# A change to a kernel

A Trainium2 kernel in raw Bass. Each change is traced through the code before it is run; then its result is given, and at the end why.

## The inputs

From the reference program:

~~~python
kernel_name = 'mk_conv_seq_d2_conv_nchw1024_d26d3c'
~~~

The reference program's inputs, by name, type and shape:

~~~text
x: float32 [2, 1024, 64, 64]
L0_conv_w1: float32 [256, 1024, 1, 1]
L0_conv_g1: float32 [256]
L0_conv_b1: float32 [256]
L0_conv_m1: float32 [256]
L0_conv_v1: float32 [256]
L0_conv_w_off: float32 [18, 256, 3, 3]
L0_conv_b_off: float32 [18]
L0_conv_w2: float32 [256, 256, 3, 3]
L0_conv_g2: float32 [256]
L0_conv_b2: float32 [256]
L0_conv_m2: float32 [256]
L0_conv_v2: float32 [256]
L0_conv_w3: float32 [1024, 256, 1, 1]
L0_conv_g3: float32 [1024]
L0_conv_b3: float32 [1024]
L0_conv_m3: float32 [1024]
L0_conv_v3: float32 [1024]
L1_conv_Wt: float32 [512, 1024]
L1_conv_Wp: float32 [512, 1024]
L1_conv_Wg: float32 [512, 1024]
L1_conv_Wz: float32 [1024, 512]
L1_conv_gn_w: float32 [1024]
L1_conv_gn_b: float32 [1024]
~~~

## The kernel

This version passes the check below. Parts that the changes do not touch are left out, as marked.

~~~python
import concourse.bass as bass
from concourse import mybir
from contextlib import ExitStack
import math
fp32 = mybir.dt.float32
f32r = mybir.dt.float32r
i32 = mybir.dt.int32
ALU = mybir.AluOpType
ACT = mybir.ActivationFunctionType
AX = mybir.AxisListType
IMGS, CIN, CMID, SIDE, CP = 2, 1024, 256, 64, 512
PIX = SIDE * SIDE
NPX = 512
CHUNKS = PIX // NPX
ROWS = NPX // SIDE
TILES = NPX // 128
KIN, KMID, KCP = CIN // 128, CMID // 128, CP // 128
TAPS = 9
# ... lines 19 to 26 left out
WZ_COLS = KCP * CIN
# ... lines 28 to 43 left out
ONE = 1
class Stage:
    def __init__(self, nc, ctx, tag):
        self.nc, self.ctx, self.tag = nc, ctx, tag
        self.used, self.from_zero = [], []
        ctx.callback(self.clear)
    def block(self):
        engines = (self.nc.sync, self.nc.scalar, self.nc.vector, self.nc.gpsimd, self.nc.tensor)
        for i, sem in enumerate(self.used):
            engines[i % len(engines)].sem_inc(sem, ONE)
        self.nc.all_engine_barrier()
        return self.ctx.enter_context(self.nc.Block())
    def clear(self):
        self.nc.clear_and_free_semaphores(self.used + self.from_zero)
        self.nc.all_engine_barrier()
    def sb(self, name, shape, dt=fp32):
        return self.ctx.enter_context(self.nc.sbuf_tensor(f"{self.tag}_{name}", shape, dt))
    def sbs(self, name, n, shape, dt=fp32):
        return [self.sb(f"{name}{i}", shape, dt) for i in range(n)]
    def banks(self, name, n):
        return [self.ctx.enter_context(self.nc.psum_tensor(f"{self.tag}_{name}{i}", [128, NPX], fp32)) for i in range(n)]
    def sem(self, name):
        self.used.append(self.nc.alloc_semaphore(f"{self.tag}_{name}"))
        return self.used[-1]
    def zero_sem(self, name):
        self.from_zero.append(self.nc.alloc_semaphore(f"{self.tag}_{name}"))
        return self.from_zero[-1]
    def sems(self, name, n):
        return [self.sem(f"{name}{i}") for i in range(n)]
def skewed(eng, step):
    step((0, 0, 0), None)
    with eng.Fori(0, CHUNKS // 2 - 1) as j:
        step((2 * j + 1, j, 1), (2 * j, j, 0))
        step((2 * j + 2, j + 1, 0), (2 * j + 1, j, 1))
    step((CHUNKS - 1, CHUNKS // 2 - 1, 1), (CHUNKS - 2, CHUNKS // 2 - 1, 0))
    step(None, (CHUNKS - 1, CHUNKS // 2 - 1, 1))
# ... lines 80 to 95 left out
def stage_front(nc, d):
    with ExitStack() as ctx:
# ... lines 98 to 124 left out
        FLF = s.sb("flf", [128, PIX // 128, NOFF])
# ... lines 126 to 140 left out
        x_in, xh_done, xl_done, x_used = s.sems("x_in", 4), s.sems("xh_done", 4), s.sems("xl_done", 4), s.sems("x_used", 4)
# ... lines 142 to 151 left out
        def store_patches(eng, img, n, b, dy):
            patch = d["patch"][img].rearrange("(a b) c -> b a c", b=PAD)
            for row in range(2):
                for dx in range(2):
                    c = 256 * (2 * dy + dx)
                    dst = patch[1 - dx:1 - dx + SIDE, bass.DynSlice(n * ROWS + (row + 1 - dy), TILES, 2), c:c + 256]
                    eng.dma_start(dst, PXS[b][SIDE * row:SIDE * row + SIDE, :, :]).then_inc(px_out[b], 16)
        def tables(eng, e, img, chain, count):
# ... lines 160 to 179 left out
            fy, fx = (FLF[:].rearrange("p t (k c) -> p t k c", c=2)[:, :, :, c] for c in range(2))
# ... lines 181 to 186 left out
        block = s.block()
        @block.sync
        def _(sp):
# ... lines 190 to 207 left out
            def load(img, n):
                for q in range(4):
                    sp.wait_ge(xl_done[q], ONE + n + CHUNKS * img)
                    sp.dma_start(XIN[q][:], x_v[img][:, 2 * q:2 * q + 2, bass.ds(n * NPX, NPX)]).then_inc(x_in[q], 16)
            def store(img, n, b):
                sp.wait_ge(px_act, ONE + n + (CHUNKS * img + 1))
                sp.wait_ge(px_dve, ONE + n + (CHUNKS * img + 1))
                store_patches(sp, img, n, b, 0)
# ... lines 216 to 237 left out
        def _(pool):
            nc.gpsimd.memset(ZERO, 0.0).then_inc(zero_set, 1)
            def load(i, b):
                pool.dma_start(PRF[b][:], d["wpack"][:, bass.ds(i * PREP, PREP)]).then_inc(prep_in[b], 16)
# ... lines 242 to 270 left out
        def _(act):
# ... lines 272 to 279 left out
            for img in range(IMGS):
                def step(cur, prev):
# ... lines 282 to 287 left out
                    if prev is not None:
                        n, _, b = prev
                        m = n + CHUNKS * img
                        act.wait_ge(x_used[3], ONE + m + 1)
                        for k in range(KMID):
                            nc.scalar.activation(O1[b][:, k, :], ACC[b][k][:], ACT.Relu,
                                                 bias=BI1[:, k:k + 1], scale=SC1[:, k:k + 1]).then_inc(o1_done, 1)
# ... lines 295 to 303 left out
                        nc.scalar.activation(PXS[b][:, 0:2, :], TR[0][:].rearrange("p (t c) -> p t c", t=2), ACT.Copy).then_inc(px_act, 1)
# ... lines 305 to 310 left out
                with act.Fori(0, CHUNKS // 2) as j:
                    for b in range(2):
# ... lines 313 to 315 left out
                        nc.scalar.activation(Y[1][:], YP[b][0:OFFM, :].rearrange("p (r c) -> p r c", c=SIDE), ACT.Copy).then_inc(y_done, 1)
        @block.vector
        def _(v):
# ... lines 319 to 329 left out
            nc.vector.tensor_tensor(SC1[:], SC1[:], BN1[:, 0, :], ALU.mult).then_inc(dve_chain, 1)
            v.wait_ge(dve_chain, ONE + 6)
            nc.vector.tensor_tensor(BI1[:], SC1[:], BN1[:, 2, :], ALU.mult).then_inc(dve_chain, 1)
# ... lines 333 to 338 left out
            for img in range(IMGS):
                def step(cur, prev):
                    if cur is not None:
                        n = cur[0]
                        for q in range(4):
                            v.wait_ge(xh_done[q], ONE + n + (CHUNKS * img + 1))
                            nc.vector.tensor_tensor(XL[q][:], XIN[q][:], XH[q][:].bitcast(fp32), ALU.subtract).then_inc(xl_done[q], 1)
                    if prev is not None:
                        n, _, b = prev
                        m = n + CHUNKS * img
                        for k in range(KMID):
                            v.wait_ge(o1h_done, ONE + m * 2 + (k + 1))
                            nc.vector.tensor_tensor(O1L[:, k, bass.ds(n * ROWS + 1, ROWS), 1:1 + SIDE],
                                                    O1[b][:, k, :].rearrange("p (r c) -> p r c", c=SIDE),
                                                    O1H[:, k, bass.ds(n * ROWS + 1, ROWS), 1:1 + SIDE].bitcast(fp32),
                                                    ALU.subtract).then_inc(o1l_done, 1)
                        v.wait_ge(tr_done, ONE + m * 2 + 2)
                        v.wait_ge(px_out[b], ONE + prev[1] * 128 + 128 * (CHUNKS // 2) * img)
                        nc.vector.tensor_copy(PXS[b][:, 2:4, :], TR[1][:].rearrange("p (t c) -> p t c", t=2)).then_inc(px_dve, 1)
# ... lines 358 to 367 left out
        def _(pe):
# ... lines 369 to 371 left out
            for img in range(IMGS):
                def transposes(prev):
                    n, _, b = prev
# ... lines 375 to 384 left out
                def step(cur, prev):
                    if cur is not None:
                        n, _, b = cur
                        for q in range(4):
                            pe.wait_ge(xl_done[q], ONE + n + (CHUNKS * img + 1))
                            for kk in range(2):
                                k = 2 * q + kk
                                for m in range(KMID):
                                    at = k * CMID + 128 * m
                                    last = product(nc, ACC[b][m][:], W1H[:, at:at + 128], W1L[:, at:at + 128],
                                                   XH[q][:, kk, :], XL[q][:, kk, :], k == 0, k == KIN - 1)
                            last.then_inc(x_used[q], 1)
                            if q == 1 and prev is not None:
                                transposes(prev)
                    else:
                        transposes(prev)
                skewed(pe, step)
                def off_step(cur, prev):
                    if cur is not None:
                        n, _, b = cur
                        pe.wait_ge(o1l_done, ONE + 2 * CHUNKS * (img + 1))
                        for i in range(6):
                            k, dy = i // 3, i % 3
                            rows = bass.ds(n * ROWS + dy, ROWS)
# ... lines 409 to 411 left out
                    if prev is not None:
# ... lines 413 to 417 left out
                            for dx in range(3):
                                last = nc.tensor.matmul(OP[:, t * NOFF:(t + 1) * NOFF],
                                                        Y[dx][:].rearrange("p r c -> p (r c)")[:, 128 * t:128 * t + 128],
                                                        SEL[:, dx, :], start=(dx == 0), stop=(dx == 2))
# ... lines 422 to 441 stand in the diff
    def load_weights(self, sp):
# ... lines 443 to 450 stand in the diff
        sp.wait_ge(self.v_done, ONE + n * KCP + KCP)
        self.load_t(sp, n + 1)
    def store(self, sp, n, m):
        sp.wait_ge(self.zs_done, ONE + n * KIN + m + 1)
        sp.dma_start(self.d["z"][self.img][bass.ds(n, 1), :, m, :].rearrange("a p n -> p (a n)"), self.ZS[m % 2][:]).then_inc(self.z_out[m % 2], 16)
    def wait_stores(self, sp):
        sp.wait_ge(self.ag_done, ONE + 1)
        sp.dma_start(self.d["zag"][self.img], self.ZAG[:]).then_inc(self.ag_out, 16)
# ... lines 459 to 473 stand in the diff
    def act_high(self, act, n, k, b):
        act.wait_ge(self.v_done, ONE + n * KCP + k + 1)
        self.nc.scalar.activation(self.YH[b][:, k, :], self.UB[k % 2][:], ACT.Identity, bias=self.COEF[:, 0:1]).then_inc(self.yh_done, 1)
    def dve_y(self, v, n, b=0):
        nc = self.nc
# ... lines 479 to 485 stand in the diff
    def dve_low(self, v, n, k, b):
        v.wait_ge(self.yh_done, ONE + n * KCP + k + 1)
        self.nc.vector.scalar_tensor_tensor(out=self.YL[b][:, k, :], in0=self.UB[k % 2][:], scalar=self.COEF[:, 0:1],
                                            in1=self.YH[b][:, k, :].bitcast(fp32), op0=ALU.add, op1=ALU.subtract).then_inc(self.yl_done, 1)
    def pe_start(self, pe):
        pe.wait_ge(self.w_in, ONE + 32)
    def pe_tile(self, pe, n, m, b=0):
        pe.wait_ge(self.yl_done, ONE + n * KCP + KCP)
        pe.wait_ge(self.zs_done, ONE + n * KIN + max(m - self.nb + 1, 0))
        for k in range(KCP):
            at = k * CIN + 128 * m
# ... lines 497 to 579 stand in the diff
        nc.vector.tensor_tensor(self.DEV[:], self.AG[:, 0:1], self.MU[:], ALU.subtract).then_inc(self.chain, 1)
        v.wait_ge(self.chain, ONE + 3)
        nc.vector.tensor_tensor(self.DEV[:], self.DEV[:], self.DEV[:], ALU.mult).then_inc(self.chain, 1)
        v.wait_ge(self.chain, ONE + 4)
        nc.vector.tensor_tensor(self.DEV[:], self.DEV[:], self.AG[:, 1:2], ALU.add).then_inc(self.chain, 1)
# ... lines 585 to 587 left out
        nc.vector.tensor_scalar(self.FA[:], self.GN[:, 0, :], self.RS[:], None, ALU.mult).then_inc(self.chain, 1)
        v.wait_ge(self.chain, ONE + 7)
        nc.vector.tensor_scalar(self.FB[:], self.FA[:], self.MU[:], None, ALU.mult).then_inc(self.chain, 1)
# ... lines 591 to 602 stand in the diff
        self.nc.scalar.activation(self.STD[:], self.PM[:, 1:2], ACT.Sqrt, scale=1.0 / 128, bias=self.EPSC[:]).then_inc(self.std_done, 1)
        act.wait_ge(self.ready, ONE + 1)
    def load(self, sp, n, g):
        b, per = g % 2, self.per
        sp.wait_ge(self.sum_done, ONE + n * KIN + max(g - 1, 0) * per)
        for dst, src, got in ((self.Z, "z", self.z_in), (self.X, "x1", self.x_in)):
            sp.dma_start(dst[b][:], self.d[src][self.img][bass.ds(n, 1), :, g * per:(g + 1) * per, :].rearrange("a p k n -> p (a k) n")).then_inc(got[b], 16)
    def dve(self, v, n, m):
        g, i = m // self.per, m % self.per
        b, uses = g % 2, 16 * self.groups // 2
        v.wait_ge(self.z_in[b], ONE + n * uses + 16 * (g // 2 + 1))
        v.wait_ge(self.x_in[b], ONE + n * uses + 16 * (g // 2 + 1))
        v.wait_ge(self.out_done[b], ONE + n * uses + 16 * (g // 2))
        self.nc.vector.scalar_tensor_tensor(out=self.O[b][:, i, :], in0=self.Z[b][:, i, :], scalar=self.FA[:, m:m + 1], in1=self.X[b][:, i, :],
                                            op0=ALU.mult, op1=ALU.add).then_inc(self.sum_done, 1)
    def act(self, act, n, m):
        g, i = m // self.per, m % self.per
        o = self.O[g % 2][:, i, :]
        act.wait_ge(self.sum_done, ONE + n * KIN + m + 1)
        self.nc.scalar.activation(o, o, ACT.Identity, bias=self.FB[:, m:m + 1]).then_inc(self.o_done, 1)
    def store(self, sp, n, g):
        per = self.per
        sp.wait_ge(self.o_done, ONE + n * KIN + (g + 1) * per)
        sp.dma_start(self.out_v[:, g * per:(g + 1) * per, bass.ds(n * NPX, NPX)], self.O[g % 2][:]).then_inc(self.out_done[g % 2], 16)
# ... lines 627 to 665 stand in the diff
        TILE_COLS = KIN * 128
        WH, WL = s.sb("wh", [128, WL1_COLS], f32r), s.sb("wl", [128, WL1_COLS], f32r)
        XS = s.sbs("xs", 2, [128, KIN // 2, NPX])
        XH, XL = s.sbs("xh", 2, [128, KIN, NPX], f32r), s.sbs("xl", 2, [128, KIN, NPX], f32r)
        GS, TS = s.sbs("gs", 2, [128, NPX]), s.sbs("ts", 2, [128, NPX])
        PG, JUNK = s.sb("pg", [128, NPX]), s.sb("junk", [128, NPX])
        GSUM = s.sb("gsum", [128, KCP])
        SUMS = s.sb("sums", [128, 3, KCP])
        TOT, COEF, ONES = s.sb("tot", [128, 3]), s.sb("coef", [128, 3]), s.sb("ones", [128, 128])
        NBK = 6
        OB = s.banks("ob", NBK)
        f = FinWork(nc, s, d, fin_img, 1) if fin_img is not None else None
        PT = s.banks("pt", 1)[0]
        w_in, ones_in = s.sems("w_in", 3 * KCP), s.sem("ones_in")
        x_in, xh_done, xl_done = s.sems("x_in", 2), s.sem("xh_done"), s.sem("xl_done")
        mm_done = s.sem("mm_done")
        g_done, pg_done, ppg_done, t_done, t_out = s.sem("g_done"), s.sem("pg_done"), s.sem("ppg_done"), s.sem("t_done"), s.sems("t_out", 2)
        gsum_done, sums_set = s.sem("gsum_done"), s.sem("sums_set")
        tot_done, totp_done, coef_done, coef_out = s.sem("tot_done"), s.sem("totp_done"), s.sem("coef_done"), s.sem("coef_out")
        block = s.block()
        @block.sync
        def _(sp):
            def load_x(n, q):
                sp.wait_ge(xl_done, ONE + n * 2 + max(q - 1, 0))
                sp.dma_start(XS[q][:], d["x1"][img][bass.ds(n, 1), :, 4 * q:4 * q + 4, :].rearrange("a p k n -> p (a k) n")).then_inc(x_in[q], 16)
            def store_t(n, o):
                sp.wait_ge(t_done, ONE + n * KCP + o + 1)
# ... lines 693 to 705 stand in the diff
                        load_x(cur[0], q)
                if prev is not None:
                    n = prev[0]
                    if f:
                        f.load(sp, n, 0)
                    for o in range(KCP):
                        for m in (2 * o, 2 * o + 1):
                            if f:
                                if m + 1 < KIN:
                                    f.load(sp, n, m + 1)
                                f.store(sp, n, m)
                        store_t(n, o)
            skewed(sp, step)
            sp.wait_ge(coef_done, ONE + 1)
            sp.dma_start(d["coef"][img], COEF[:]).then_inc(coef_out, 16)
            for b in range(2):
                sp.wait_ge(t_out[b], ONE + 16 * KCP * CHUNKS // 2)
            sp.wait_ge(coef_out, ONE + 16)
            if f:
# ... lines 725 to 732 stand in the diff
                    for q in range(2):
                        act.wait_ge(x_in[q], ONE + n * 16 + 16)
# ... lines 735 to 740 stand in the diff
                        act.wait_ge(gsum_done, ONE + n * KCP + max(o - 1, 0))
                        nc.scalar.activation(GS[o % 2][:], OB[(3 * o) % NBK][:], ACT.Copy,
                                             accum_out=GSUM[:, o:o + 1]).then_inc(g_done, 1)
                        if f:
                            f.act(act, n, 2 * o)
                            f.act(act, n, 2 * o + 1)
                        act.wait_ge(mm_done, ONE + n * (3 * KCP) + 3 * o + 3)
                        act.wait_ge(t_out[o % 2], ONE + n * (16 * KCP // 2) + 16 * (o // 2))
                        nc.scalar.activation(TS[o % 2][:], OB[(3 * o + 2) % NBK][:], ACT.Copy).then_inc(t_done, 1)
            skewed(act, step)
        @block.vector
# ... lines 752 to 759 stand in the diff
                    for q in range(2):
                        v.wait_ge(xh_done, ONE + n * 2 + q + 1)
                        nc.vector.tensor_tensor(XL[b][:, 4 * q:4 * q + 4, :], XS[q][:], XH[b][:, 4 * q:4 * q + 4, :].bitcast(fp32),
# ... lines 763 to 768 stand in the diff
                        v.wait_ge(ppg_done, ONE + n * KCP + o)
                        nc.vector.tensor_tensor(SUMS[:, 0, o:o + 1], SUMS[:, 0, o:o + 1], GSUM[:, o:o + 1], ALU.add).then_inc(gsum_done, 1)
                        P = OB[(3 * o + 1) % NBK]
                        nc.vector.tensor_tensor_reduce(out=PG[:], in0=P[:], in1=GS[o % 2][:], scale=1.0, scalar=SUMS[:, 1, o:o + 1], op0=ALU.mult,
                                                       op1=ALU.add, accum_out=SUMS[:, 1, o:o + 1]).then_inc(pg_done, 1)
# ... lines 774 to 777 left out
                        nc.vector.tensor_tensor_reduce(out=JUNK[:], in0=P[:], in1=PG[:], scale=1.0, scalar=SUMS[:, 2, o:o + 1], op0=ALU.mult,
                                                       op1=ALU.add, accum_out=SUMS[:, 2, o:o + 1]).then_inc(ppg_done, 1)
            skewed(v, step)
            v.wait_ge(gsum_done, ONE + CHUNKS * KCP)
            v.wait_ge(ppg_done, ONE + CHUNKS * KCP)
            nc.vector.reduce_sum(TOT[:], SUMS[:], AX.X).then_inc(tot_done, 1)
            v.wait_ge(totp_done, ONE + 1)
            for i in range(3):
                ins = nc.vector.tensor_scalar(COEF[:, i:i + 1], PT[:, i:i + 1], ALPHA2[i], None, ALU.mult)
# ... lines 787 to 794 stand in the diff
                    if o == 0:
                        pe.wait_ge(xl_done, ONE + n * 2 + 2)
                    done, kind = (g_done, ppg_done, t_done)[o % 3], o // 3
                    pe.wait_ge(done, ONE + n * KCP + max(kind - 1, 0))
                    for k in range(KIN):
                        at = o * TILE_COLS + 128 * k
# ... lines 801 to 807 stand in the diff
            pe.wait_ge(tot_done, ONE + 1)
            nc.tensor.matmul(PT[:, 0:3], ONES[:], TOT[:], start=True, stop=True).then_inc(totp_done, 1)
def stage_gather(nc, d, tag, img, z_img, GSLOTS):
    with ExitStack() as ctx:
        s = Stage(nc, ctx, tag)
        W2H, W2L = s.sb("w2h", [128, W2_COLS], f32r), s.sb("w2l", [128, W2_COLS], f32r)
        W3H, W3L = s.sb("w3h", [128, W3_COLS], f32r), s.sb("w3l", [128, W3_COLS], f32r)
        G = s.sbs("g", GSLOTS, [128, 4, CMID])
        S = s.sbs("s", SSLOTS, [128, CMID])
        STH, STL = s.sbs("sth", 3, [128, NPX], f32r), s.sbs("stl", 3, [128, NPX], f32r)
        O2H, O2L = s.sb("o2h", [128, KMID, NPX], f32r), s.sb("o2l", [128, KMID, NPX], f32r)
        XR = s.sbs("xr", XSLOTS, [128, NPX])
        IDX = s.sbs("idx", 2, [128, TILES * TAPS], i32)
        WTS = s.sbs("wts", 2, [128, 4, TILES * TAPS])
# ... lines 822 to 827 left out
        ACC, TR, OB = s.banks("acc", KMID), s.banks("tr", 3), s.banks("ob", 2)
        consts_in, eps_set, std_done, bn_chain = s.sem("consts_in"), s.sem("eps_set"), s.sem("std_done"), s.sem("bn_chain")
        w2_in, w3_in = s.sems("w2_in", len(W2_GROUPS)), s.sem("w3_in")
        tab_in = s.sems("tab_in", 2)
        g_in, g_used = [s.zero_sem(f"g_in{i}") for i in range(GSLOTS)], s.sems("g_used", GSLOTS)
        c0_done, corner_done = s.sem("c0_done"), s.sem("corner_done")
        tr_done, sth_done, stl_done, blk_done = s.sem("tr_done"), s.sem("sth_done"), s.sem("stl_done"), s.sem("blk_done")
        o2_done, o2h_done, o2l_done = s.sem("o2_done"), s.sem("o2h_done"), s.sem("o2l_done")
        w3_done, xr_in, xr_done, x1_done, x1_out = s.sem("w3_done"), s.sems("xr_in", XSLOTS), s.sem("xr_done"), s.sem("x1_done"), s.sems("x1_out", XSLOTS)
        consts = [(IDENT[:], d["ident"]), (BN2[:], d["bn2"]), (BN3[:], d["bn3"])]
        z = ZWork(nc, s, d, z_img, 1, 1) if z_img is not None else None
        O2 = z.UB if z else s.sbs("o2", KMID, [128, NPX])
        x_v = d["x"].rearrange("i (k p) n -> i k p n", p=128)[img]
        x1_v = d["x1"][img]
        block = s.block()
        @block.sync
        def _(sp):
            def load_tables(n, b, j):
# ... lines 846 to 848 left out
                sp.dma_start(IDX[b][:], d["idx"][img][bass.ds(n, 1)].rearrange("a p n -> p (a n)")).then_inc(tab_in[b], 16)
                sp.dma_start(WTS[b][:], d["wts"][img][bass.ds(n, 1)].rearrange("a p c n -> p (a c) n")).then_inc(tab_in[b], 16)
            def load_x(n, m, first):
                if not first:
                    sp.wait_ge(x1_out[m % XSLOTS], ONE + n * (16 * KIN // XSLOTS) + 16 * (m // XSLOTS))
                sp.dma_start(XR[m % XSLOTS][:], x_v[m][:, bass.ds(n * NPX, NPX)]).then_inc(xr_in[m % XSLOTS], 16)
            load_tables(0, 0, None)
            for dst, src in consts:
                sp.dma_start(dst, src).then_inc(consts_in, 16)
# ... lines 858 to 860 left out
            for i, t in enumerate(W2_GROUPS):
                at = slice(t * KMID * CMID, (W2_GROUPS + (TAPS,))[i + 1] * KMID * CMID)
                for w, src in ((W2H, d["wsplit"][0]), (W2L, d["wsplit"][1])):
                    sp.dma_start(w[:, at].bitcast(fp32), src[:, W2_AT:W2_AT + W2_COLS][:, at]).then_inc(w2_in[i], 16)
# ... lines 865 to 870 left out
            def step(cur, last):
# ... lines 872 to 879 left out
                for m in range(KIN):
                    if last is not None:
                        wait_apart(sp, x1_done, ONE + last * KIN + m + 1, tab_in[0], 32)
                        sp.dma_start(x1_v[bass.ds(last, 1), :, m, :].rearrange("a p n -> p (a n)"), XR[m % XSLOTS][:]).then_inc(x1_out[m % XSLOTS], 16)
# ... lines 884 to 896 left out
        def _(pool):
            with pool.Fori(0, CHUNKS // 2) as j:
                for b in range(2):
                    n = j * 2 + b
                    wait_apart(pool, tab_in[b], ONE + j * 32 + 32, tab_in[0], 32)
                    for u in range(UNITS):
                        t, i = u // TILES, u % TILES
                        wait_apart(pool, g_used[u % GSLOTS], ONE + n * (UNITS // GSLOTS) + u // GSLOTS, tab_in[0], 32)
                        pool.indirect_dma_start(G[u % GSLOTS][:].rearrange("p a c -> p (a c)"), None, d["patch"][img],
                                                bass.IndirectOffsetOnAxis(ap=IDX[b][:, i * TAPS + t:i * TAPS + t + 1], axis=0)
                                                ).then_inc(g_in[u % GSLOTS], 16)
        @block.scalar
        def _(act):
# ... lines 910 to 912 left out
            nc.scalar.activation(ST3[:], BN3[:, 3, :], ACT.Sqrt, bias=EPSC[:]).then_inc(std_done, 1)
            act.wait_ge(bn_chain, ONE + 6)
            def step(cur, last):
                n, prev = None if cur is None else cur[0], last is not None
                if n is not None:
                    W = WTS[cur[2]]
# ... lines 919 to 923 left out
                for t in range(TAPS):
                    if n is not None:
                        for i in range(TILES):
                            u = t * TILES + i
                            act.wait_ge(g_in[u % GSLOTS], n * (16 * UNITS // GSLOTS) + 16 * (u // GSLOTS + 1))
                            nc.scalar.activation(S[u % SSLOTS][:], G[u % GSLOTS][:, 0, :], ACT.Copy,
                                                 scale=W[:, 0, i * TAPS + t:i * TAPS + t + 1]).then_inc(c0_done, 1)
# ... lines 931 to 958 left out
        def _(v):
# ... lines 960 to 965 left out
            nc.vector.tensor_tensor(SC3[:], SC3[:], BN3[:, 0, :], ALU.mult).then_inc(bn_chain, 1)
            v.wait_ge(bn_chain, ONE + 2)
            nc.vector.tensor_tensor(BI2[:], SC2[:], BN2[:, 2, :], ALU.mult).then_inc(bn_chain, 1)
            nc.vector.tensor_tensor(BI3[:], SC3[:], BN3[:, 2, :], ALU.mult).then_inc(bn_chain, 1)
# ... lines 970 to 972 left out
            def step(cur, last):
                n, prev = None if cur is None else cur[0], last is not None
                if n is not None:
                    W = WTS[cur[2]]
# ... lines 977 to 979 left out
                for t in range(TAPS):
                    if prev:
                        for m in W3_TILES.get(t - 1, ()):
                            v.wait_ge(w3_done, ONE + last * KIN + m + 1)
                            v.wait_ge(xr_in[m % XSLOTS], ONE + last * (16 * KIN // XSLOTS) + 16 * (m // XSLOTS + 1))
                            nc.vector.scalar_tensor_tensor(out=XR[m % XSLOTS][:], in0=OB[m % 2][:], scalar=SC3[:, m:m + 1], in1=XR[m % XSLOTS][:],
                                                           op0=ALU.mult, op1=ALU.add).then_inc(xr_done, 1)
# ... lines 987 to 1019 left out
        def _(pe):
            pe.wait_ge(consts_in, ONE + 16 * len(consts))
            def step(cur, last):
                n, prev = None if cur is None else cur[0], last is not None
                for t in range(TAPS):
# ... lines 1025 to 1033 left out
                    if t and z and n is not None:
                        if t == 1 and not prev:
                            z.pe_start(pe)
                        z.pe_tile(pe, n, t - 1)
                    if n is not None:
                        for u in range(t * TILES, (t + 1) * TILES):
                            pe.wait_ge(g_used[u % GSLOTS], ONE + n * (UNITS // GSLOTS) + (u // GSLOTS + 1))
                        for k in range(KMID):
                            b = t * KMID + k
                            if not (isinstance(n, int) and n == 0 and b < 3):
# ... lines 1044 to 1064 left out
            overlapped(pe, step)
def build(nc, d):
# ... lines 1067 to 1072 left out
    d["x1"] = [dram(f"x1_{i}", [CHUNKS, 128, KIN, NPX]) for i in range(IMGS)]
    d["t"] = [dram(f"t{i}", [CHUNKS, 128, KCP, NPX]) for i in range(IMGS)]
    d["z"] = [dram(f"z{i}", [CHUNKS, 128, KIN, NPX]) for i in range(IMGS)]
    d["coef"] = [dram(f"coef{i}", [128, 3]) for i in range(IMGS)]
    d["zag"] = [dram(f"zag{i}", [128, 2]) for i in range(IMGS)]
    stage_front(nc, d)
    stage_gather(nc, d, "ga", 0, None, 18)
# ... lines 1080 to 1087 stand in the diff
    from concourse.bass_utils import run_bass_kernel_spmd as run
    nc = bacc.Bacc("TRN2", target_bir_lowering=False, num_devices=1)
    g = {k: np.ascontiguousarray(v) for k, v in inputs.items()}
    F = np.float32
# ... lines 1092 to 1110 left out
    arrays = {
# ... lines 1112 to 1115 left out
        "bn3": chan(*[g[f"L0_conv_{c}3"] for c in "gbmv"]), "gn": chan(g["L1_conv_gn_w"], g["L1_conv_gn_b"]),
# ... lines 1117 to 1123 left out
~~~

## The check

Each version is built for the chip and then run in the instruction-level simulator with its race detector on. The run must end, and the outputs must be finite and agree with the reference within bounds. A version can fail by a data race, a semaphore race, a deadlock, NaN or inf, wrong values, a read of memory that it has not written, or a refusal by the build. The simulator fills memory that was never written with NaN and refuses most reads of bytes that still belong to an earlier tile.

## Change 1, to the kernel above

~~~diff
--- before.py
+++ after.py
@@ -422,20 +422,23 @@
                         last.then_inc(op_done, 1)
                 skewed(pe, off_step)
 class ZWork:
-    def __init__(self, nc, s, d, img, banks, bufs):
-        self.nc, self.d, self.img = nc, d, img
+    def __init__(self, nc, s, d, img, banks, bufs, keep=False):
+        self.nc, self.d, self.img, self.keep = nc, d, img, keep
         self.WZH, self.WZL = s.sb("wzh", [128, WZ_COLS], f32r), s.sb("wzl", [128, WZ_COLS], f32r)
         self.bufs = bufs
-        self.TB = s.sbs("tb", bufs, [128, KCP, NPX])
+        self.TB = s.sb("tb", [128, KCP, NPX])
         self.UB = s.sbs("ub", 2, [128, NPX])
         self.YH, self.YL = s.sbs("yh", bufs, [128, KCP, NPX], f32r), s.sbs("yl", bufs, [128, KCP, NPX], f32r)
-        self.ZS = s.sbs("zs", 2, [128, NPX])
+        if keep:
+            self.ZALL = s.sb("zall", [128, CHUNKS * KIN, NPX])
+        else:
+            self.ZS = s.sbs("zs", 2, [128, NPX])
         self.ZST = s.sb("zst", [128, CHUNKS * KIN, 6])
         self.COEF = s.sb("coef", [128, 3])
         self.ZAG = s.sb("zag", [128, 2])
         self.ZB = s.banks("zb", banks)
         self.nb = banks
-        self.w_in, self.coef_in, self.t_in = s.sem("zw_in"), s.sem("coef_in"), s.sems("t_in", bufs)
+        self.w_in, self.coef_in, self.t_in = s.sem("zw_in"), s.sem("coef_in"), s.sem("t_in")
         self.u_done, self.v_done, self.yh_done, self.yl_done = s.sem("u_done"), s.sem("v_done"), s.sem("yh_done"), s.sem("yl_done")
         self.z_done, self.zs_done, self.st_done = s.sem("z_done"), s.sem("zs_done"), s.sem("st_done")
         self.z_out, self.ag_done, self.ag_out = s.sems("z_out", 2), s.sem("ag_done"), s.sem("ag_out")
@@ -443,8 +446,8 @@
         for i, w in enumerate((self.WZH, self.WZL)):
             sp.dma_start(w[:].bitcast(fp32), self.d["wsplit"][i][:, WZ_AT:WZ_AT + WZ_COLS]).then_inc(self.w_in, 16)
         sp.dma_start(self.COEF[:], self.d["coef"][self.img]).then_inc(self.coef_in, 16)
-    def load_t(self, sp, n, b=0):
-        sp.dma_start(self.TB[b][:], self.d["t"][self.img][bass.ds(n, 1)].rearrange("a p k n -> p (a k) n")).then_inc(self.t_in[b], 16)
+    def load_t(self, sp, n):
+        sp.dma_start(self.TB[:], self.d["t"][self.img][bass.ds(n, 1)].rearrange("a p k n -> p (a k) n")).then_inc(self.t_in, 16)
     def load_t_next(self, sp, n):
         if isinstance(n, int) and n == CHUNKS - 1:
             return
@@ -459,15 +462,15 @@
         for b in range(2):
             sp.wait_ge(self.z_out[b], ONE + 16 * KIN * CHUNKS // 2)
         sp.wait_ge(self.ag_out, ONE + 16)
-    def act_y(self, act, n, h=None, b=0):
+    def act_y(self, act, n, b=0):
         nc = self.nc
         act.wait_ge(self.coef_in, ONE + 16)
-        act.wait_ge(self.t_in[b], ONE + (n if h is None else h) * 16 + 16)
+        act.wait_ge(self.t_in, ONE + n * 16 + 16)
         if self.bufs == 1:
             act.wait_ge(self.z_done, ONE + n * KIN)
         for k in range(KCP):
             act.wait_ge(self.yl_done, ONE + n * KCP + max(k - 1, 0))
-            nc.scalar.activation(self.UB[k % 2][:], self.TB[b][:, k, :], ACT.Identity, bias=self.COEF[:, 1:2], scale=self.COEF[:, 2:3]).then_inc(self.u_done, 1)
+            nc.scalar.activation(self.UB[k % 2][:], self.TB[:, k, :], ACT.Identity, bias=self.COEF[:, 1:2], scale=self.COEF[:, 2:3]).then_inc(self.u_done, 1)
             if k:
                 self.act_high(act, n, k - 1, b)
         self.act_high(act, n, KCP - 1, b)
@@ -479,7 +482,7 @@
         v.wait_ge(self.coef_in, ONE + 16)
         for k in range(KCP):
             v.wait_ge(self.u_done, ONE + n * KCP + k + 1)
-            nc.vector.tensor_tensor(self.UB[k % 2][:], self.UB[k % 2][:], self.TB[b][:, k, :], ALU.mult).then_inc(self.v_done, 1)
+            nc.vector.tensor_tensor(self.UB[k % 2][:], self.UB[k % 2][:], self.TB[:, k, :], ALU.mult).then_inc(self.v_done, 1)
             if k:
                 self.dve_low(v, n, k - 1, b)
         self.dve_low(v, n, KCP - 1, b)
@@ -497,83 +500,50 @@
             ins = product(self.nc, self.ZB[m % self.nb][:], self.WZH[:, at:at + 128], self.WZL[:, at:at + 128],
                           self.YH[b][:, k, :], self.YL[b][:, k, :], k == 0, k == KCP - 1)
         ins.then_inc(self.z_done, 1)
+    def zs(self, n, m):
+        if self.keep:
+            return self.ZALL[:, bass.ds(n * KIN + m, 1), :].rearrange("p a n -> p (a n)")
+        return self.ZS[m % 2][:]
     def act_store(self, act, n, m):
         act.wait_ge(self.z_done, ONE + n * KIN + m + 1)
-        act.wait_ge(self.z_out[m % 2], ONE + n * (16 * KIN // 2) + 16 * (m // 2))
-        act.wait_ge(self.st_done, ONE + n * KIN + max(m - 1, 0))
-        self.nc.scalar.activation(self.ZS[m % 2][:], self.ZB[m % self.nb][:], ACT.Copy).then_inc(self.zs_done, 1)
+        if not self.keep:
+            act.wait_ge(self.z_out[m % 2], ONE + n * (16 * KIN // 2) + 16 * (m // 2))
+            act.wait_ge(self.st_done, ONE + n * KIN + max(m - 1, 0))
+        self.nc.scalar.activation(self.zs(n, m), self.ZB[m % self.nb][:], ACT.Copy).then_inc(self.zs_done, 1)
     def dve_stats(self, v, n, m):
         v.wait_ge(self.zs_done, ONE + n * KIN + m + 1)
-        self.nc.vector.bn_stats(self.ZST[:, bass.ds(n * KIN + m, 1), :].rearrange("p a s -> p (a s)"), self.ZS[m % 2][:]).then_inc(self.st_done, 1)
+        self.nc.vector.bn_stats(self.ZST[:, bass.ds(n * KIN + m, 1), :].rearrange("p a s -> p (a s)"), self.zs(n, m)).then_inc(self.st_done, 1)
     def dve_finish(self, v):
         v.wait_ge(self.st_done, ONE + CHUNKS * KIN)
         self.nc.vector.bn_aggr(self.ZAG[:], self.ZST[:]).then_inc(self.ag_done, 1)
-def stage_z(nc, d, tag, img):
-    with ExitStack() as ctx:
-        s = Stage(nc, ctx, tag)
-        z = ZWork(nc, s, d, img, 4, 2)
-        block = s.block()
-        @block.sync
-        def _(sp):
-            z.load_t(sp, 0, 0)
-            z.load_weights(sp)
-            def step(cur, prev):
-                if cur is not None and not (isinstance(cur[0], int) and cur[0] == 0):
-                    n, h, b = cur
-                    sp.wait_ge(z.v_done, ONE + n * KCP - KCP)
-                    z.load_t(sp, n, b)
-                if prev is not None:
-                    for m in range(KIN):
-                        z.store(sp, prev[0], m)
-            skewed(sp, step)
-            z.wait_stores(sp)
-        @block.scalar
-        def _(act):
-            def step(cur, prev):
-                if cur is not None:
-                    z.act_y(act, *cur)
-                if prev is not None:
-                    for m in range(KIN):
-                        z.act_store(act, prev[0], m)
-            skewed(act, step)
-        @block.vector
-        def _(v):
-            def step(cur, prev):
-                if cur is not None:
-                    z.dve_y(v, cur[0], cur[2])
-                if prev is not None:
-                    for m in range(KIN):
-                        z.dve_stats(v, prev[0], m)
-            skewed(v, step)
-            z.dve_finish(v)
-        @block.tensor
-        def _(pe):
-            z.pe_start(pe)
-            with pe.Fori(0, CHUNKS // 2) as j:
-                for b in range(2):
-                    for m in range(KIN):
-                        z.pe_tile(pe, j * 2 + b, m, b)
 class FinWork:
-    def __init__(self, nc, s, d, img, per):
-        self.nc, self.d, self.img, self.per, self.groups = nc, d, img, per, KIN // per
-        self.Z, self.X, self.O = (s.sbs(x, 2, [128, per, NPX]) for x in ("fz", "fx", "fo"))
-        self.GN, self.AG, self.ONES = s.sb("gn", [128, 2, KIN]), s.sb("ag", [128, 2]), s.sb("fones", [128, 128])
+    def __init__(self, nc, s, d, img, per, kept=None):
+        self.nc, self.d, self.img, self.per, self.groups, self.kept = nc, d, img, per, KIN // per, kept
+        if kept:
+            self.X = [w[:].bitcast(fp32)[:, i * per * NPX:(i + 1) * per * NPX].rearrange("p (k n) -> p k n", n=NPX)
+                      for w in (kept.WZH, kept.WZL) for i in range(WZ_COLS // (per * NPX))]
+        else:
+            self.Z, self.X, self.O = (s.sbs(x, 2, [128, per, NPX]) for x in ("fz", "fx", "fo"))
+        self.GN, self.ONES = s.sb("gn", [128, 2, KIN]), s.sb("fones", [128, 128])
+        self.AG = kept.ZAG if kept else s.sb("ag", [128, 2])
+        self.c_count = 32 if kept else 48
         self.FA, self.FB = s.sb("fa", [128, KIN]), s.sb("fb", [128, KIN])
         self.MU, self.DEV, self.STD, self.RS = s.sb("mu", [128, 1]), s.sb("dev", [128, 1]), s.sb("std", [128, 1]), s.sb("rs", [128, 1])
         self.EPSC = s.sb("feps", [128, 1])
         self.PM = s.banks("pm", 1)[0]
         self.c_in, self.chain, self.mu_done, self.var_done = s.sem("fc_in"), s.sem("f_chain"), s.sem("f_mu"), s.sem("f_var")
         self.std_done, self.ready = s.sem("f_std"), s.sem("f_ready")
-        self.z_in, self.x_in, self.sum_done, self.o_done, self.out_done = s.sems("fz_in", 2), s.sems("fx_in", 2), s.sem("f_sum"), s.sem("f_o"), s.sems("f_out", 2)
+        self.z_in, self.x_in, self.sum_done, self.o_done, self.out_done = s.sems("fz_in", 2), s.sems("fx_in", len(self.X)), s.sem("f_sum"), s.sem("f_o"), s.sems("f_out", 2)
         self.out_v = d["out"].rearrange("i (k p) n -> i p k n", p=128)[img]
     def start_sp(self, sp):
         sp.dma_start(self.GN[:], self.d["gn"]).then_inc(self.c_in, 16)
-        sp.dma_start(self.AG[:], self.d["zag"][self.img]).then_inc(self.c_in, 16)
+        if not self.kept:
+            sp.dma_start(self.AG[:], self.d["zag"][self.img]).then_inc(self.c_in, 16)
         sp.dma_start(self.ONES[:], self.d["ones"]).then_inc(self.c_in, 16)
     def start_dve(self, v):
         nc = self.nc
         nc.vector.memset(self.EPSC[:], EPS).then_inc(self.chain, 1)
-        v.wait_ge(self.c_in, ONE + 48)
+        v.wait_ge(self.c_in, ONE + self.c_count)
         v.wait_ge(self.mu_done, ONE + 1)
         nc.vector.tensor_scalar(self.MU[:], self.PM[:, 0:1], 1.0 / 128, None, ALU.mult).then_inc(self.chain, 1)
         v.wait_ge(self.chain, ONE + 2)
@@ -591,12 +561,14 @@
         v.wait_ge(self.chain, ONE + 8)
         nc.vector.tensor_tensor(self.FB[:], self.GN[:, 1, :], self.FB[:], ALU.subtract).then_inc(self.ready, 1)
         v.wait_ge(self.ready, ONE + 1)
-    def start_pe(self, pe):
-        nc = self.nc
-        pe.wait_ge(self.c_in, ONE + 48)
-        nc.tensor.matmul(self.PM[:, 0:1], self.ONES[:], self.AG[:, 0:1], start=True, stop=True).then_inc(self.mu_done, 1)
+    def pe_mean(self, pe):
+        pe.wait_ge(self.c_in, ONE + self.c_count)
+        if self.kept:
+            pe.wait_ge(self.kept.ag_done, ONE + 1)
+        self.nc.tensor.matmul(self.PM[:, 0:1], self.ONES[:], self.AG[:, 0:1], start=True, stop=True).then_inc(self.mu_done, 1)
+    def pe_dev(self, pe):
         pe.wait_ge(self.chain, ONE + 5)
-        nc.tensor.matmul(self.PM[:, 1:2], self.ONES[:], self.DEV[:], start=True, stop=True).then_inc(self.var_done, 1)
+        self.nc.tensor.matmul(self.PM[:, 1:2], self.ONES[:], self.DEV[:], start=True, stop=True).then_inc(self.var_done, 1)
     def start_act(self, act):
         act.wait_ge(self.var_done, ONE + 1)
         act.wait_ge(self.chain, ONE + 1)
@@ -627,39 +599,85 @@
     def finish(self, sp):
         for b in range(2):
             sp.wait_ge(self.out_done[b], ONE + 16 * self.groups * CHUNKS // 2)
-def stage_fin(nc, d, tag, img):
+def stage_z_fin(nc, d, tag, img):
     with ExitStack() as ctx:
         s = Stage(nc, ctx, tag)
-        f = FinWork(nc, s, d, img, 4)
+        z = ZWork(nc, s, d, img, 4, 2, keep=True)
+        f = FinWork(nc, s, d, img, KIN // 2, kept=z)
+        SLOTS = len(f.X)
+        GROUPS = 2 * CHUNKS
         block = s.block()
+        def half(g):
+            return z.ZALL[:, bass.ds(g * f.per, f.per), :]
         @block.sync
         def _(sp):
+            z.load_t(sp, 0)
+            z.load_weights(sp)
             f.start_sp(sp)
-            f.load(sp, 0, 0)
-            with sp.Fori(0, CHUNKS - 1) as n:
-                f.load(sp, n, 1)
-                f.store(sp, n, 0)
-                f.load(sp, n + 1, 0)
-                f.store(sp, n, 1)
-            f.load(sp, CHUNKS - 1, 1)
-            f.store(sp, CHUNKS - 1, 0)
-            f.store(sp, CHUNKS - 1, 1)
-            f.finish(sp)
+            with sp.Fori(1, CHUNKS) as n:
+                sp.wait_ge(z.v_done, ONE + n * KCP)
+                z.load_t(sp, n)
+            def load_x1(i, slot):
+                src = d["x1"][img][bass.ds(i * (SLOTS // 2) + slot // 2, 1), :, slot % 2 * f.per:(slot % 2 + 1) * f.per, :]
+                sp.dma_start(f.X[slot], src.rearrange("a p k n -> p (a k) n")).then_inc(f.x_in[slot], 16)
+            def store(i, slot):
+                sp.wait_ge(f.o_done, ONE + (i * SLOTS + slot + 1) * f.per)
+                dst = f.out_v[:, slot % 2 * f.per:(slot % 2 + 1) * f.per, bass.ds((i * (SLOTS // 2) + slot // 2) * NPX, NPX)]
+                sp.dma_start(dst, half(i * SLOTS + slot)).then_inc(f.out_done[slot % 2], 16)
+            sp.wait_ge(z.z_done, ONE + CHUNKS * KIN)
+            for slot in range(SLOTS):
+                load_x1(0, slot)
+            with sp.Fori(0, GROUPS // SLOTS - 1) as i:
+                for slot in range(SLOTS):
+                    sp.wait_ge(f.sum_done, ONE + (i * SLOTS + slot + 1) * f.per)
+                    load_x1(i + 1, slot)
+                    store(i, slot)
+            for slot in range(SLOTS):
+                store(GROUPS // SLOTS - 1, slot)
+            for b in range(2):
+                sp.wait_ge(f.out_done[b], ONE + 16 * GROUPS // 2)
         @block.scalar
         def _(act):
+            def step(cur, prev):
+                if cur is not None:
+                    z.act_y(act, cur[0], cur[2])
+                if prev is not None:
+                    for m in range(KIN):
+                        z.act_store(act, prev[0], m)
+            skewed(act, step)
             f.start_act(act)
             with act.Fori(0, CHUNKS) as n:
                 for m in range(KIN):
-                    f.act(act, n, m)
+                    act.wait_ge(f.sum_done, ONE + n * KIN + m + 1)
+                    nc.scalar.activation(z.zs(n, m), z.zs(n, m), ACT.Identity, bias=f.FB[:, m:m + 1]).then_inc(f.o_done, 1)
         @block.vector
         def _(v):
+            def step(cur, prev):
+                if cur is not None:
+                    z.dve_y(v, cur[0], cur[2])
+                if prev is not None:
+                    for m in range(KIN):
+                        z.dve_stats(v, prev[0], m)
+            skewed(v, step)
+            z.dve_finish(v)
             f.start_dve(v)
-            with v.Fori(0, CHUNKS) as n:
-                for m in range(KIN):
-                    f.dve(v, n, m)
+            with v.Fori(0, GROUPS // SLOTS) as i:
+                for slot in range(SLOTS):
+                    v.wait_ge(f.x_in[slot], ONE + i * 16 + 16)
+                    for k in range(f.per):
+                        m = slot % 2 * f.per + k
+                        tile = z.zs(i * (SLOTS // 2) + slot // 2, m)
+                        nc.vector.scalar_tensor_tensor(out=tile, in0=tile, scalar=f.FA[:, m:m + 1], in1=f.X[slot][:, k, :],
+                                                       op0=ALU.mult, op1=ALU.add).then_inc(f.sum_done, 1)
         @block.tensor
         def _(pe):
-            f.start_pe(pe)
+            z.pe_start(pe)
+            with pe.Fori(0, CHUNKS // 2) as j:
+                for b in range(2):
+                    for m in range(KIN):
+                        z.pe_tile(pe, j * 2 + b, m, b)
+            f.pe_mean(pe)
+            f.pe_dev(pe)
 def stage_pgt(nc, d, tag, img, fin_img):
     with ExitStack() as ctx:
         s = Stage(nc, ctx, tag)
@@ -693,13 +711,13 @@
                 sp.dma_start(d["t"][img][bass.ds(n, 1), :, o, :].rearrange("a p n -> p (a n)"), TS[o % 2][:]).then_inc(t_out[o % 2], 16)
             for q in range(2):
                 load_x(0, q)
+            if f:
+                f.start_sp(sp)
             for o in range(3 * KCP):
                 for i, w in enumerate((WH, WL)):
                     at = WL1_AT + o * TILE_COLS
                     sp.dma_start(w[:, o * TILE_COLS:(o + 1) * TILE_COLS].bitcast(fp32), d["wsplit"][i][:, at:at + TILE_COLS]).then_inc(w_in[o], 16)
             sp.dma_start(ONES[:], d["ones"]).then_inc(ones_in, 16)
-            if f:
-                f.start_sp(sp)
             def step(cur, prev):
                 if cur is not None and not (isinstance(cur[0], int) and cur[0] == 0):
                     for q in range(2):
@@ -725,8 +743,6 @@
                 f.finish(sp)
         @block.scalar
         def _(act):
-            if f:
-                f.start_act(act)
             def step(cur, prev):
                 if cur is not None:
                     n, _, b = cur
@@ -735,6 +751,8 @@
                         nc.scalar.activation(XH[b][:, 4 * q:4 * q + 4, :], XS[q][:], ACT.Copy).then_inc(xh_done, 1)
                 if prev is not None:
                     n = prev[0]
+                    if f and isinstance(n, int) and n == 0:
+                        f.start_act(act)
                     for o in range(KCP):
                         act.wait_ge(mm_done, ONE + n * (3 * KCP) + 3 * o + 1)
                         act.wait_ge(pg_done, ONE + n * KCP + max(o - 1, 0))
@@ -752,8 +770,6 @@
         def _(v):
             nc.vector.memset(SUMS[:], 0.0).then_inc(sums_set, 1)
             v.wait_ge(sums_set, ONE + 1)
-            if f:
-                f.start_dve(v)
             def step(cur, prev):
                 if cur is not None:
                     n, _, b = cur
@@ -763,6 +779,8 @@
                                                 ALU.subtract).then_inc(xl_done, 1)
                 if prev is not None:
                     n = prev[0]
+                    if f and isinstance(n, int) and n == 0:
+                        f.start_dve(v)
                     for o in range(KCP):
                         v.wait_ge(g_done, ONE + n * KCP + o + 1)
                         v.wait_ge(mm_done, ONE + n * (3 * KCP) + 3 * o + 2)
@@ -787,8 +805,6 @@
             ins.then_inc(coef_done, 1)
         @block.tensor
         def _(pe):
-            if f:
-                f.start_pe(pe)
             def chunk(n, b):
                 for o in range(3 * KCP):
                     pe.wait_ge(w_in[o], ONE + 32)
@@ -801,7 +817,14 @@
                         ins = product(nc, OB[o % NBK][:], WH[:, at:at + 128], WL[:, at:at + 128], XH[b][:, k, :], XL[b][:, k, :],
                                       k == 0, k == KIN - 1)
                     ins.then_inc(mm_done, 1)
-            with pe.Fori(0, CHUNKS // 2) as j:
+                    if f and isinstance(n, int) and n == 0:
+                        if o == 2:
+                            f.pe_mean(pe)
+                        if o == 4:
+                            f.pe_dev(pe)
+            for b in range(2):
+                chunk(b, b)
+            with pe.Fori(1, CHUNKS // 2) as j:
                 for b in range(2):
                     chunk(j * 2 + b, b)
             pe.wait_ge(ones_in, ONE + 16)
@@ -1080,8 +1103,7 @@
     stage_pgt(nc, d, "pa", 0, None)
     stage_gather(nc, d, "gb", 1, 0, 12)
     stage_pgt(nc, d, "pb", 1, 0)
-    stage_z(nc, d, "zb", 1)
-    stage_fin(nc, d, "fb", 1)
+    stage_z_fin(nc, d, "zb", 1)
 def kernel(**inputs):
     import numpy as np
     import concourse.bacc as bacc
~~~

### Trace

1. The diff, hunk by hunk.
 - ZWork: new `keep`. `TB` becomes one buffer, `t_in` one semaphore, and `ZALL` replaces `ZS` when kept. `act_y` loses `h`.
 - `load_t`, `act_y` and `dve_y` index the single `TB`. `zs(n, m)` chooses the output tile, and `act_store` skips two waits when kept.
 - `stage_z` is removed. FinWork gets `kept`: `X` becomes views of `WZH`/`WZL`, `AG` becomes `ZAG`, and `c_count` is 32 or 48.
 - `start_pe` is split into `pe_mean` and `pe_dev`.
 - `stage_fin` becomes `stage_z_fin`.
 - `stage_pgt`: `f.start_sp` moves before the weights. `f.start_act` and `f.start_dve` move into `step` under a test on `prev`. `pe_mean`/`pe_dev` move into `chunk` after `o == 2` and `o == 4`, and chunks 0 and 1 are peeled.
 - `build` calls `stage_z_fin(nc, d, "zb", 1)`.

2. Space of `stage_z_fin`, per partition. `WZH`+`WZL` take 2 × 16384 = 32768, `TB` 8192, `UB` 4096, `YH`+`YL` 4 × 8192 = 32768, and `ZALL` 64 × 2048 = 131072. These sum to 208896. The small ones are `ZST` 1536, `COEF` 12, `ZAG` 8, `GN` 64, `ONES` 512, `FA`+`FB` 64, four columns 16 and `EPSC` 4, which is 2216. The total is 211112. The Trainium skill (SBUF) gives 224 KiB less 16 KiB of DMA scratch, or about 208 KiB. It fits by about 1,700; rounding the small tensors up to 32 bytes adds under 200. PSUM holds four `zb` banks and one `pm`.

3. Is the single `TB` overwritten early? `sp.wait_ge(z.v_done, ONE + n * KCP)` precedes `z.load_t(sp, n)`. For n=1 it needs 1+4, the four multiplies of chunk 0, each of which follows its `u_done`. For n=7 it needs 1+28. Both readers are finished, and load n-1 had landed because `act_y` waited `t_in` ≥ 1+16n for it. Only one load is in flight on `t_in`, so no mixed count arises. Closed.

4. `YH[b]` with two buffers: `act_y(n)` runs after `act_store` of chunk n-2, which waited `z_done` up to (n-2)·8+8. PE has finished with that buffer. `YL` follows through `yh_done`. Closed.

5. `X` overlays the weights: 4096/(4·512) = 2 views each, 4 slots. The first loads follow `sp.wait_ge(z.z_done, ONE + CHUNKS * KIN)`, which is 65, the last matmul of all. The reload of slot s in trip i waits `sum_done` ≥ 1+(4i+s+1)·4, exactly that slot's readers. For i=0, s=0 this is 5. The last reload, i=2, s=3, waits 49. The index of `half(4i+slot)` starts at 16i+4·slot. `zs` gives (2i+slot//2)·8 + 4·(slot%2), the same. `out_done[b]` ends at 1+8·16 = 129, the value waited for. Closed.

6. `AG` kept: `bn_aggr` increments `ag_done`, `pe_mean` waits for it, and DVE reads `AG` after `mu_done`. `c_in` gets two loads, 32. In the last phase DVE sums in place after `st_done` 65, ACT adds `FB` after `sum_done`, and the store follows `o_done`. `stage_z_fin` calls `start_act` and `start_dve` unconditionally. Closed.

7. `stage_pgt` with `fin_img=0` (call "pb"). When does `if f and isinstance(n, int) and n == 0: f.start_dve(v)` fire? It stands under `prev is not None` with `n = prev[0]`. The calls of `skewed` are:
 - `step((0, 0, 0), None)`: cur is integer 0, prev is None, so the branch is not entered.
 - in `eng.Fori(0, CHUNKS // 2 - 1) as j`: prev is `(2 * j, j, 0)`, then `(2 * j + 1, j, 1)`. `j` is the value of a runtime loop, so `2 * j` is an expression and not a Python int. `isinstance(n, int)` is False.
 - after the loop: prev is `(CHUNKS - 2, ...)` = 6, then 7. These are ints but not 0.
 Chunk 0 as prev exists only inside the loop, as `2 * j` with j=0. The integer test that works for `cur` never holds for `prev`. Neither `start_dve` nor `start_act` is emitted in "pb". No hunk alters `skewed`.

8. Consequences on PE. `chunk(0, 0)` has a real integer 0, so both its branches are emitted. After o=2 `pe_mean` waits `c_in` ≥ 49, which three loads satisfy, and raises `f_mu`. After o=4 `pe_dev` does `pe.wait_ge(self.chain, ONE + 5)`. `chain` is incremented only in `start_dve`, so it stays 1 against 6 for ever. PE stops with `mm_done` at 1+5. That is a certain hang if the run lives so long.

9. Consequences on DVE. `FA` is written only by `nc.vector.tensor_scalar(self.FA[:], ...)` in `start_dve`, and `FB` likewise. Both are fresh tensors of this stage. `FinWork.dve` reads `scalar=self.FA[:, m:m + 1]`. The call in `stage_pgt` stands in lines 774 to 777, which are left out. The visible `f.act(act, n, 2 * o)` waits `sum_done`, which only `dve` raises, so the call must lie in DVE's loop, and that gap in the `o` loop is where it fits.

10. Which is met first? The first trip on DVE does XL of chunk 0, XL of chunk 1, then o=0 of prev. It needs `g_done` ≥ 2, which ACT gives after `mm_done` ≥ 2, and `mm_done` ≥ 3 for P. PE delivers five products before stopping, so both arrive. `z_in[0]` and `x_in[0]` need 17: SP issues `f.load(sp, n, 0)` after `load_x(1, q)`, and its own wait is `sum_done` ≥ 1, already true. `out_done[0]` ≥ 1 is true. So DVE reaches the read of `FA[:, 0:1]` without anything from PE beyond o=1. PE's blocked wait does not end a run while other engines still move. The read of bytes nobody wrote in this stage is therefore reached before everything stands still. Those bytes are either NaN fill or data of an earlier stage's tensor.

11. Earlier stages: "ga" has no ZWork. "pa" has `f` None, so only PE's peeling touches it: chunks 0 and 1, then j=1..3 give 2..7, all eight. "gb" uses `bufs` = 1: `load_t_next` waits `v_done` ≥ 1+4n+4 before the next load, and `act_y` waits `t_in` ≥ 1+16n+16. Its own call lines are left out. Nothing printed fails before "pb".

12. Weighing. `stage_z_fin` holds by its printed waits. The fault is the type test on `prev` in `stage_pgt`, certain on every schedule. It leaves `FA`/`FB` unwritten and `chain` at 1. The forecast is a refused read of unwritten or stale `FA` on DVE in "pb". The second candidate is the hang of PE at `pe_dev`, should that read be let through.

Verdict before the run: it reads memory that it has not written, or goes out of bounds (chance of passing: 3 in 100).

### Result

The version read memory that it had not written, or went out of bounds.

~~~text
RuntimeError: Attempt to read data for sbuf tensor pb_fa (id: 222) accessed memory that's potentially conflicting with
  - gb_zs0 (line 60, 
~~~

## Trying a fix

Step 7 found it, and step 10 placed it. `pb_fa` is `FA`, whose bytes still belong to `gb_zs0`; the message is cut after "line 60,". The repair must emit both starts once, after chunk 0's splits: `prev is None` marks exactly that call.

~~~diff
--- before.py
+++ after.py
@@ -750,8 +750,8 @@
                         act.wait_ge(x_in[q], ONE + n * 16 + 16)
                         nc.scalar.activation(XH[b][:, 4 * q:4 * q + 4, :], XS[q][:], ACT.Copy).then_inc(xh_done, 1)
+                if f and prev is None:
+                    f.start_act(act)
                 if prev is not None:
                     n = prev[0]
-                    if f and isinstance(n, int) and n == 0:
-                        f.start_act(act)
                     for o in range(KCP):
                         act.wait_ge(mm_done, ONE + n * (3 * KCP) + 3 * o + 1)
@@ -778,8 +778,8 @@
                         nc.vector.tensor_tensor(XL[b][:, 4 * q:4 * q + 4, :], XS[q][:], XH[b][:, 4 * q:4 * q + 4, :].bitcast(fp32),
                                                 ALU.subtract).then_inc(xl_done, 1)
+                if f and prev is None:
+                    f.start_dve(v)
                 if prev is not None:
                     n = prev[0]
-                    if f and isinstance(n, int) and n == 0:
-                        f.start_dve(v)
                     for o in range(KCP):
                         v.wait_ge(g_done, ONE + n * KCP + o + 1)
~~~

`FA` and `FB` are written before the loop. No cycle forms: chunk 0's `XH` and `XL` precede the starts, PE needs neither `g_done` nor `ppg_done` before `pe_dev`, and SP issues the three constants without waiting. `chain` reaches 6, then `var_done`, `std_done` and `ready` follow. No count or space changes. The remaining risk is a hidden fault in `stage_z_fin`, which has not yet run; its printed waits and its total of 211112 bytes hold, so a pass is likely. Chance of passing: 87 in 100.

The patched version passed the check.

The pass confirms that both starts are emitted before `FA` is read, and that `pe_dev` gets its `chain` count; it was not run on a chip. The patch cures the fault. It gives up an overlap: the Scalar and Vector engines now wait for PE's mean and deviation products before they split chunk 1. PE's own test needs no mending, since `chunk(b, b)` passes it a Python 0. Neither hunk was tested alone.

## Why change 1 failed

The rule comes from the check's text and the message: most reads of bytes that still belong to an earlier tensor are refused until they are written. The failure of the type test comes from the code.

Before the change, `f.start_act(act)` and `f.start_dve(v)` stood under `if f:` alone, ahead of `step`, so both were always emitted.

A chip would be harmed (not run). `FA` and `FB` would be stale, and `pe_dev` would wait for `chain` at 6 while it stays at 1, by the code's counts.

The trace in hindsight. Step 7 decided it, through `isinstance` on `prev`; steps 9 and 10 carried it to the `FA` read, and the message confirms stale bytes rather than NaN fill.

Step 5 is false in "65, the last matmul of all". 65 is `ONE` plus 64, the last ZWork product; `pe_mean` and `pe_dev` issue two more matmuls, which read neither `WZH` nor `WZL`, so the overlay still closes.

Step 10 is false in placing `XL` of chunk 0 in the first trip: the call `step((0, 0, 0), None)` ahead of the loop does it, and the first trip begins with `XL` of chunk 1. The path to the `FA` read is the same.

Step 9 placed the call to `f.dve` in left-out lines by inference from `sum_done`; the message reports a read of `pb_fa`, which bears out that the call exists but does not show its line. Step 11 rested partly on unseen calls.

The second fault, which step 8 foresaw at `pe_dev`, is absent from the patched version, since `start_dve` now raises `chain`. That version's pass also settles the `stage_z_fin` steps for the simulator.

To carry over. When setup is moved under a Python type or value test inside a step that a skewed driver calls, list every argument the driver passes, since chunk 0 may come as a loop value; then check that the setup is emitted once, before its first reader.
